# A change to a kernel

A Trainium2 kernel in raw Bass. Each change is traced through the code before it is run; then its result is given, and at the end why.

## The inputs

The reference program's inputs, by name, type and shape:

~~~text
x: float32 [3125, 64]
src: int32 [103125]
dst: int32 [103125]
edge_attr_64: float32 [103125, 64]
L0_gnn_enc_node_w: float32 [64, 64]
L0_gnn_enc_node_b: float32 [64]
L0_gnn_enc_edge_w: float32 [64, 64]
L0_gnn_enc_edge_b: float32 [64]
L0_gnn_ln_g: float32 [4, 64]
L0_gnn_ln_b: float32 [4, 64]
L0_gnn_mlp1_w: float32 [4, 64, 128]
L0_gnn_mlp1_b: float32 [4, 128]
L0_gnn_mlp_ln_g: float32 [4, 128]
L0_gnn_mlp_ln_b: float32 [4, 128]
L0_gnn_mlp2_w: float32 [4, 128, 64]
L0_gnn_mlp2_b: float32 [4, 64]
L0_gnn_t: float32 [4]
~~~

## The kernel

This version passes the check below. Parts that the changes do not touch are left out, as marked.

~~~python
import concourse.bass as bass
from concourse import mybir
from contextlib import ExitStack
P = 128
F = 64
HID = 128
LAYERS = 4
NODES = 3125
EDGES = 103125
NT = -(-NODES // P)
NP_ROWS = NT * P
HALVES = 2
CH = 1024
KT = CH // P
BANK = 512
SLOTS = 3
XS = 4
SQ = 32
NSQ = CH // SQ
FB = F // SQ
NSTORE = P // SQ
EA = -(-EDGES // HALVES)
EB = EDGES - EA
COLS = -(-EA // BANK) * BANK
NCH = -(-COLS // CH)
ROWS = P // HALVES
RC = COLS // ROWS
SKIP = (COLS - EA) // P
BOUNDARY_ROW = NCH * CH * HALVES
ZERO_ROW = BOUNDARY_ROW + 1
TABLE_ROWS = BOUNDARY_ROW + 2
EPS_MSG = 1e-7
LN_EPS = 1e-5
BIG = 1.5e38
FAR = 1 << 20
GROUPS = [(0, 4), (4, 4), (8, 4), (12, 4), (16, 4), (20, 3), (23, 2)]
NG = len(GROUPS)
TG = 4
H0_GROUPS = [(0, 7), (7, 7), (14, 7), (21, 4)]
KEY_SLOTS = 3
KEEP_CHUNKS = 2
KEEP_SLOTS = 2
NKEEP = -(-NCH // KEEP_CHUNKS)
GB = 5
PIECES_1H = NT // GB
SPLIT = 2
PARTS = [(0, SPLIT), (SPLIT, PIECES_1H)]
CHOSEN = [c for c in range(NCH) if c % 2 == 0 and 4 <= c <= 48]
NB1H = len(CHOSEN)
EARLY = NB1H
PART_SCALE = [2.0 ** 14, 2.0 ** 13, 2.0 ** 11, 2.0 ** 7, 2.0 ** -1]
BANK_COLS = HALVES * BANK
SUB = NB1H * BANK_COLS // P
assert ROWS * RC == COLS and sum(n for _, n in GROUPS) == NT and sum(n for _, n in H0_GROUPS) == NT
def width(c):
    return min(CH, COLS - c * CH)
def tiles(c):
    return width(c) // P
def first_tile(c):
    return SKIP if c == 0 else 0
def one_hot_bank(layer, c):
    n = CHOSEN.index(c) if c in CHOSEN else None
    return None if layer == 0 and n is not None and n >= EARLY else n
def built_in(layer, n):
    return layer == (0 if n < EARLY else 1)
def banks_before(layer, n):
    return n if layer == 0 else EARLY + (layer - 1) * NB1H + n
def loads_before(layer, n):
    return n if layer == 1 else EARLY + (layer - 2) * NB1H + n
def gathered_tiles(layer, c):
    return tiles(c) if one_hot_bank(layer, c) is None else BANK // P
def part_of(i):
    return 0 if i < SPLIT else 1
def keep_chunks(b):
    return range(b * KEEP_CHUNKS, min((b + 1) * KEEP_CHUNKS, NCH))
GATHERS_UP_TO = []
# ... lines 77 to 81 left out
def gnn_kernel(nc, x_nodes, x_t, dst_stream, src_tiles, src_banks, attr_t, enc_node_w, enc_node_b, enc_edge_w, enc_edge_b,
# ... lines 83 to 86 left out
    ALU, ACT, AX = mybir.AluOpType, mybir.ActivationFunctionType, mybir.AxisListType
# ... lines 88 to 92 left out
    with ExitStack() as ctx:
        def sb(name, shape, dt=f32):
            return ctx.enter_context(nc.sbuf_tensor(name, shape, dt))
        def slots(name, n, shape, dt=f32):
            return [sb(f"{name}{s}", shape, dt) for s in range(n)]
        def sem(name):
            return ctx.enter_context(nc.semaphore(name))
        def sems(name, n):
            return [sem(f"{name}{s}") for s in range(n)]
# ... lines 102 to 111 left out
        w2_mean = sb("w2_mean", [HID, LAYERS])
        b2_mean = sb("b2_mean", [P, LAYERS])
        g1c = sb("g1c", [HID, LAYERS])
        b1c = sb("b1c", [HID, LAYERS])
        lng = sb("lng", [P, LAYERS, F])
        lnb = sb("lnb", [P, LAYERS, F])
        tcol = sb("tcol", [P, LAYERS])
        keep8 = slots("keep", KEEP_SLOTS, [P, KEEP_CHUNKS * CH], u8)
        one_hot = sb("one_hot", [P, PIECES_1H, GB, BANK_COLS], fp8)
        z_parts = sb("z_parts", [P, NT, 3, F], bf16)
        scale_of = sb("scale_of", [P, NT])
        bit_words = sb("bit_words", [P, GB], i32)
        idx = sb("idx", [P, NCH * KT * HALVES], i32)
# ... lines 125 to 142 left out
        x_sb = sb("x_sb", [P, NT, F])
        z_sb = sb("z_sb", [P, NT, F])
        h_sb = sb("h_sb", [P, NT, F])
        agg = sb("agg", [P, NT, 2 * F])
        shared = sb("shared", [P, 4 * TG * HID + 4 * TG * F])
        def carve(at, n, inner):
            return shared[:, at:at + TG * inner * n].rearrange("p (s t e) -> p s t e", s=n, e=inner)
# ... lines 150 to 153 left out
        BW = BANK_COLS // 4
# ... lines 155 to 162 left out
        sq2 = slots("sq2", 2, [P, TG, F])
        sq3 = [attr[2][:, s * TG * F:(s + 1) * TG * F].rearrange("p (t f) -> p t f", f=F) for s in range(2)]
        zn = slots("zn", 2, [P, TG, F])
        yn = [attr[s][:, 0:TG * F].rearrange("p (t f) -> p t f", f=F) for s in range(2)]
        var1, sd1, rstd1 = (slots(n, 2, [P, TG]) for n in ("var1", "sd1", "rstd1"))
        var2, sd2, rstd2 = (slots(n, 2, [P, TG]) for n in ("var2", "sd2", "rstd2"))
        var3, sd3, rstd3, mean3 = (slots(n, 2, [P, TG]) for n in ("var3", "sd3", "rstd3", "mean3"))
# ... lines 170 to 201 left out
        X = [ctx.enter_context(nc.psum_tensor(f"X{s}", [P, CH], f32)) for s in range(XS)]
# ... lines 203 to 206 left out
        def ends_at(layer):
            return X[(layer + 1) * NCH % XS][0:1, :]
# ... lines 209 to 223 left out
        z_ready, z_stored = sem("z_ready"), sem("z_stored")
# ... lines 225 to 231 left out
        ends_ready, ends_stored = sem("ends_ready"), sem("ends_stored")
        agg_gathered = sems("agg_gathered", NG)
        nb_ready = sem("nb_ready")
        node_step, in_ready, in_t, in_copied = sem("node_step"), sem("in_ready"), sem("in_t"), sem("in_copied")
        hidden_ready, var1_ready, sd1_ready = sem("hidden_ready"), sem("var1_ready"), sem("sd1_ready")
        hid_ready, hid_t, hid_copied, conv_ready = sem("hid_ready"), sem("hid_t"), sem("hid_copied"), sem("conv_ready")
        h_added, h_sq, var2_ready, sd2_ready = sem("h_added"), sem("h_sq"), sem("var2_ready"), sem("sd2_ready")
        zn_ready, y_ready, y_sq, var3_ready, sd3_ready = sem("zn_ready"), sem("y_ready"), sem("y_sq"), sem("var3_ready"), sem("sd3_ready")
        fin_ready, out_stored = sem("fin_ready"), sem("out_stored")
        block = ctx.enter_context(nc.Block())
        N_X, N_DST, N_CONST, N_PARAM = 3, 6, 3, 7
        PREP_CHUNKS = range(1, 1 + NT)
        @block.sync
        def _(sp):
# ... lines 246 to 248 left out
            for h in range(HALVES):
                sp.dma_start(dnow[h * ROWS:(h + 1) * ROWS, :], dst_now[h]).then_inc(dst_landed, 16)
                sp.dma_start(dbef[h * ROWS:(h + 1) * ROWS, :], dst_before[h]).then_inc(dst_landed, 16)
                sp.dma_start(last_i[:, h:h + 1], dst_stream[h:h + 1, COLS:COLS + 1].broadcast_to([P, 1])).then_inc(dst_landed, 16)
            sp.dma_start(idx[:, :], src_tiles).then_inc(idx_landed, 16)
            sp.wait_ge(consts_set, 1)
# ... lines 255 to 257 left out
            def load_attr(g):
                if g >= SLOTS:
                    sp.wait_ge(attr_used, g - SLOTS + 1)
                c = g % NCH
                sp.dma_start(attr[g % SLOTS][:, 0:width(c)], attr_t[c * P:(c + 1) * P, 0:width(c)])\
                    .then_inc(attr_landed[g % SLOTS], 16)
            def load_keep(k):
                layer, b = k // NKEEP, k % NKEEP
                if k >= KEEP_SLOTS:
                    layer_was, b_was = (k - KEEP_SLOTS) // NKEEP, (k - KEEP_SLOTS) % NKEEP
                    sp.wait_ge(pen_ready, layer_was * NCH + keep_chunks(b_was)[-1] + 1)
                at = b * KEEP_CHUNKS * CH
                n = sum(width(c) for c in keep_chunks(b))
                for h in range(HALVES):
                    sp.dma_start(keep8[k % KEEP_SLOTS][h * F:(h + 1) * F, 0:n],
                                 keep_stream[h][:, at:at + n].broadcast_to([F, n])).then_inc(keep_landed[k % KEEP_SLOTS], 16)
            def load_bits(n):
                if n == 0:
                    sp.wait_ge(bits_stored, 16)
                    sp.wait_ge(z_split, 1)
                if n >= 2:
                    sp.wait_ge(built, (n - 1) * PIECES_1H)
                if n >= EARLY:
                    sp.wait_ge(z_split, 2)
                sp.dma_start(bits_now[n % 2].bitcast(u8).rearrange("p (r c) -> p r c", c=BANK_COLS),
                             bits_dram[:, n * BANK_COLS:(n + 1) * BANK_COLS].unsqueeze(0)
                             .broadcast_to([P, PIECES_1H + 1, BANK_COLS])).then_inc(bits_landed[n % 2], 16)
            def store_part(n, part):
                a, b = PARTS[part]
                sp.wait_ge(built, n * PIECES_1H + b)
                sp.dma_start(one_hot_dram[n * P:(n + 1) * P, a:b], one_hot[:, a:b]).then_inc(hot_stored[part], 16)
# ... lines 289 to 366 left out
        def _(pool):
            nc.gpsimd.memset(ident[:, :], 0.0).then_inc(ident_set, 1)
            pool.wait_ge(ident_set, 1)
            nc.gpsimd.affine_select(out=ident[:, :], in_=ident[:, :], compare_op=ALU.not_equal, fill=1.0, base=0,
                                    pattern=[[-1, P]], channel_multiplier=1).then_inc(ident_set, 1)
            nc.gpsimd.iota(node_i[:, :], pattern=[[P, NT]], base=0, channel_multiplier=1).then_inc(pool_set, 1)
            nc.gpsimd.memset(gath[0][:, 0:SKIP * HALVES * F], 0.0).then_inc(pool_set, 1)
            pool.wait_ge(pool_set, 2)
            pool.wait_ge(ident_set, 2)
            def settle():
                pool.sem_inc(settled, 1)
            def gather_keys(i):
                if i == 0:
                    pool.wait_ge(rows_found, 1)
                    pool.wait_ge(keys_stored, 16)
                if i >= KEY_SLOTS:
                    pool.wait_ge(keys_counted, i - KEY_SLOTS + 1)
                settle()
                pool.indirect_dma_start(out=key_rows[i % KEY_SLOTS], out_offset=None, in_=keys_dram,
                                        in_offset=bass.IndirectOffsetOnAxis(ap=row_i[:, i:i + 1], axis=0))\
                    .then_inc(keys_gathered[i % KEY_SLOTS], 16)
            for layer in range(LAYERS):
                if layer == 0:
                    pool.wait_ge(idx_landed, 16)
                    pool.wait_ge(z_stored, 16 * len(H0_GROUPS))
                else:
                    pool.wait_ge(z_stored, 16 * (len(H0_GROUPS) + layer * NG))
                for c in range(NCH):
                    g = layer * NCH + c
                    s = g % SLOTS
                    if g >= SLOTS:
                        pool.wait_ge(x_ready, g - SLOTS + 1)
                    settle()
                    for n in range(first_tile(c) * HALVES, gathered_tiles(layer, c) * HALVES):
                        col = c * KT * HALVES + n
                        pool.indirect_dma_start(out=gath[s][:, n * F:(n + 1) * F], out_offset=None, in_=z_table,
                                                in_offset=bass.IndirectOffsetOnAxis(ap=idx[:, col:col + 1], axis=0))\
                            .then_inc(gathered[s], 16)
                    if layer == 0 and c in PREP_CHUNKS:
                        gather_keys(c - PREP_CHUNKS[0])
                pool.wait_ge(stored[0], 16 * NSTORE * ((layer + 1) * NCH // 2 + ((layer + 1) * NCH) % 2))
                pool.wait_ge(stored[1], 16 * NSTORE * ((layer + 1) * NCH // 2))
                pool.wait_ge(ends_stored, 16 * (layer + 1))
                if layer == 0:
                    pool.wait_ge(zero_stored, 16)
                    pool.wait_ge(pos_ready, 1)
                settle()
                for i, (t0, n) in enumerate(GROUPS):
                    for t in range(t0, t0 + n):
                        pool.indirect_dma_start(out=agg[:, t, :], out_offset=None, in_=rows_table,
                                                in_offset=bass.IndirectOffsetOnAxis(ap=pos_i[:, t:t + 1], axis=0))\
                            .then_inc(agg_gathered[i], 16)
        @block.tensor
        def _(pe):
# ... lines 421 to 432 left out
            def edge_product(layer, c):
                g = layer * NCH + c
                s = g % SLOTS
                pe.wait_ge(attr_landed[s], 16 * (g // SLOTS + 1))
                if g >= XS:
                    pe.wait_ge(num_ready, g - XS + 1)
                for b in range(0, width(c), BANK):
                    last = nc.tensor.matmul(X[g % XS][:, b:b + BANK], enc_edge2[:, :], attr[s][:, b:b + BANK],
                                            start=True, stop=False)
                last.then_inc(attr_used, 1)
            def add_by_one_hot(layer, c, part):
                x = X[(layer * NCH + c) % XS]
# ... lines 445 to 449 left out
                for i in range(*PARTS[part]):
                    if built_in(layer, n):
                        pe.wait_ge(built, n * PIECES_1H + i + 1)
                    for k in range(GB):
                        for third in range(3):
                            for h in range(HALVES):
                                last = nc.tensor.matmul(x[h * F:(h + 1) * F, BANK:CH], z_parts[:, i * GB + k, third, :],
                                                        one_hot[:, i, k, h * BANK:(h + 1) * BANK], start=False,
                                                        stop=(i * GB + k == NT - 1 and third == 2))
                    last.then_inc(used, 1)
            def add_rows(layer, c):
                g = layer * NCH + c
                s = g % SLOTS
                pe.wait_ge(gathered[s], 16 * GATHERS_UP_TO[g])
                for k in range(gathered_tiles(layer, c)):
                    last = nc.tensor.matmul(X[g % XS][:, k * P:(k + 1) * P], gath[s][:, k * P:(k + 1) * P], ident[:, :],
                                            is_transpose=True, start=False, stop=((k + 1) * P % BANK == 0))
                last.then_inc(x_ready, 1)
            def turn_in(q, i, n):
                if q >= 2:
                    pe.wait_ge(in_copied, q - 1)
                for k in range(n):
                    nc.tensor.matmul(in_bank[q % 2][0:F, k * P:(k + 1) * P], z_sb[:, GROUPS[i][0] + k, :], ident[:, :],
                                     is_transpose=True, start=k == 0, stop=False)
                pe.wait_ge(in_ready, q + 1)
                for k in range(n):
                    last = nc.tensor.matmul(in_bank[q % 2][0:F, k * P:(k + 1) * P], node_in[q % 2][:, k, :], ident[:, :],
                                            is_transpose=True, start=False, stop=k == n - 1)
                last.then_inc(in_t, 1)
            def hidden(q, i, n, layer):
                pe.wait_ge(in_copied, q + 1)
                for k in range(n):
                    last = nc.tensor.matmul(hid_bank[q % 2][:, k * HID:(k + 1) * HID], inT[q % 2][:, k * P:(k + 1) * P],
                                            w1[:, layer, :], start=True, stop=True)
                last.then_inc(hidden_ready, 1)
            def turn_hid(q, i, n):
                pe.wait_ge(hid_ready, q + 1)
                for k in range(n):
                    last = nc.tensor.transpose(turn_bank[q % 2][:, k * P:(k + 1) * P], hid[q % 2][:, k, :], ident[:, :])
                last.then_inc(hid_t, 1)
            def convolve(q, i, n, layer):
                pe.wait_ge(hid_copied, q + 1)
                for k in range(n):
                    last = nc.tensor.matmul(conv_bank[q % 2][:, k * F:(k + 1) * F], hidT[q % 2][:, k * P:(k + 1) * P],
                                            w2[:, layer, :], start=True, stop=True)
                last.then_inc(conv_ready, 1)
            for layer in range(LAYERS):
                if layer > 0:
                    pe.wait_ge(h_added, layer * NG)
                edge_product(layer, 0)
                edge_product(layer, 1)
# ... lines 501 to 514 left out
                for n in range(2):
                    last = nc.tensor.matmul(ends_at(layer)[:, (n + 1) * P:(n + 2) * P], state[g % 2][:, n, w - 1:w], ident[:, :],
                                            start=True, stop=True)
                last.then_inc(ends_t, 1)
                pe.wait_ge(ends_ready, layer + 1)
                if layer == 0:
                    pe.wait_ge(weights_ready, 1)
                for i in range(NG + 1):
                    q = layer * NG + i
                    if i < NG:
                        turn_in(q, i, GROUPS[i][1])
                    if i >= 1:
                        turn_hid(q - 1, i - 1, GROUPS[i - 1][1])
                    if i < NG:
                        hidden(q, i, GROUPS[i][1], layer)
                    if i >= 1:
                        convolve(q - 1, i - 1, GROUPS[i - 1][1], layer)
        @block.scalar
        def _(act):
            def penalties(layer, c):
                g = layer * NCH + c
                s = g % SLOTS
                w = width(c)
                k, at = layer * NKEEP + c // KEEP_CHUNKS, c % KEEP_CHUNKS * CH
                act.wait_ge(keep_landed[k % KEEP_SLOTS], 16 * HALVES * (k // KEEP_SLOTS + 1))
                if g >= SLOTS:
                    act.wait_ge(num_ready, g - SLOTS + 1)
                nc.scalar.activation(decay[s][:, 0:w], keep8[k % KEEP_SLOTS][:, at:at + w], ACT.Copy,
                                     scale=BIG, bias=-BIG).then_inc(pen_ready, 1)
            def messages(layer, c):
                g = layer * NCH + c
                s = g % SLOTS
                w = width(c)
                act.wait_ge(x_ready, g + 1)
                if g >= SLOTS:
                    act.wait_ge(weighted, g - SLOTS + 1)
                nc.scalar.activation(msg[s][:, 0:w], X[g % XS][:, 0:w], ACT.Relu, bias=edge_bias[:, :]).then_inc(msg_ready, 1)
                act.wait_ge(msg_ready, g + 1)
                nc.scalar.activation(X[g % XS][:, 0:w], msg[s][:, 0:w], ACT.Copy, scale=tcol[:, layer:layer + 1])\
                    .then_inc(tm_ready, 1)
# ... lines 555 to 567 left out
            def load_part(layer, n, part):
                a, b = PARTS[part]
                act.wait_ge(used, (banks_before(layer, n) - 1) * PIECES_1H + b)
                if layer <= 2:
                    act.wait_ge(hot_stored[part], 16 * (EARLY if layer == 1 else NB1H))
                act.dma_start(one_hot[:, a:b].bitcast(f32), one_hot_dram[n * P:(n + 1) * P, a:b].bitcast(f32)).then_inc(hot_landed[part], 16)
            def denominators(layer, i):
                t, n = GROUPS[i]
                act.wait_ge(agg_gathered[i], 16 * n * (layer + 1))
                nc.scalar.activation(nb[(layer * NG + i) % 2][:, 0:n, :].rearrange("p t (f j) -> p t f j", f=FB),
                                     agg_parts[:, t:t + n, :, 0, :], ACT.Copy, bias=1e-16)\
                    .then_inc(nb_ready, 1)
            def copy_in(q, n):
                act.wait_ge(in_t, q + 1)
                nc.scalar.activation(inT[q % 2][0:F, 0:n * P], in_bank[q % 2][0:F, 0:n * P], ACT.Copy).then_inc(in_copied, 1)
            def square_hidden(q, n):
                act.wait_ge(hidden_ready, q + 1)
                for k in range(n):
                    last = nc.scalar.activation(sq1[q % 2][:, k, :], hid_bank[q % 2][:, k * HID:(k + 1) * HID], ACT.Square,
                                                accum_out=var1[q % 2][:, k:k + 1])
                last.then_inc(var1_ready, 1)
            def deviation(count, ready, var, sd, n, scale, done):
                act.wait_ge(ready, count)
                nc.scalar.activation(sd[:, 0:n], var[:, 0:n], ACT.Sqrt, bias=eps_col[:, :], scale=scale).then_inc(done, 1)
            def copy_hid(q, n, layer):
                act.wait_ge(hid_t, q + 1)
                nc.scalar.activation(hidT[q % 2][:, 0:n * P], turn_bank[q % 2][:, 0:n * P], ACT.Relu,
                                     bias=b1c[:, layer:layer + 1], scale=g1c[:, layer:layer + 1]).then_inc(hid_copied, 1)
            def square_h(q, t, n):
                act.wait_ge(h_added, q + 1)
                nc.scalar.activation(sq2[q % 2][:, 0:n, :], h_sb[:, t:t + n, :], ACT.Square).then_inc(h_sq, 1)
            def write_z(q, t, n):
                act.wait_ge(zn_ready, q + 1)
                nc.scalar.activation(z_sb[:, t:t + n, :], zn[q % 2][:, 0:n, :], ACT.Relu).then_inc(z_ready, 1)
            def square_y(i, n):
                act.wait_ge(y_ready, i + 1)
                nc.scalar.activation(sq3[i % 2][:, 0:n, :], yn[i % 2][:, 0:n, :], ACT.Square).then_inc(y_sq, 1)
            for i, (t, n) in enumerate(H0_GROUPS):
                act.wait_ge(h0_ready, i + 1)
                nc.scalar.activation(z_sb[:, t:t + n, :], h0_bank[i][:, 0:n * F].rearrange("p (t f) -> p t f", f=F), ACT.Copy)\
                    .then_inc(h0_copied, 1)
            act.wait_ge(consts_landed, 16 * N_CONST)
            act.wait_ge(consts_set, 5)
            for layer in range(LAYERS):
                for c in range(NCH):
                    if c == 0:
                        penalties(layer, 0)
                        if layer == 0:
                            act.wait_ge(t_landed, 16)
                    messages(layer, c)
                    exponents(layer, c)
                    if c < NCH - 1:
                        penalties(layer, c + 1)
                    if layer > 0:
                        for part in range(len(PARTS)):
                            n = -1 if c == 0 else one_hot_bank(layer, c + 2 - part)
                            if n is not None and n + 1 < NB1H and not built_in(layer, n + 1):
                                load_part(layer, n + 1, part)
                act.wait_ge(ends_shifted, layer + 1)
                nc.scalar.activation(ends_exp[:, :], ends_shift[:, :], ACT.Exp).then_inc(ends_exped, 1)
                g, c = layer * NCH + NCH - 1, NCH - 1
                act.wait_ge(rows_ready, g + 1)
                n = NSQ if layer == 0 else width(c) // SQ
                for a in range(NSTORE // 2, NSTORE):
# ... lines 632 to 634 left out
                if layer == 0:
                    act.wait_ge(params_landed, 16 * N_PARAM)
                denominators(layer, 0)
                for i in range(NG + 3):
                    q = layer * NG + i
                    if 1 <= i <= NG:
                        deviation(q, var1_ready, var1[(q - 1) % 2], sd1[(q - 1) % 2], GROUPS[i - 1][1], 1.0 / HID, sd1_ready)
                    if i < NG:
                        copy_in(q, GROUPS[i][1])
                    if 2 <= i <= NG + 1:
                        square_h(q - 2, *GROUPS[i - 2])
                    if 1 <= i <= NG:
                        copy_hid(q - 1, GROUPS[i - 1][1], layer)
                    if 2 <= i <= NG + 1:
                        deviation(q - 1, var2_ready, var2[(q - 2) % 2], sd2[(q - 2) % 2], GROUPS[i - 2][1], 1.0 / F, sd2_ready)
                    if i + 1 < NG:
                        denominators(layer, i + 1)
                    if layer < LAYERS - 1:
                        if 2 <= i <= NG + 1:
                            write_z(q - 2, *GROUPS[i - 2])
                    elif i >= 3:
                        square_y(i - 3, GROUPS[i - 3][1])
                        deviation(i - 2, var3_ready, var3[(i - 3) % 2], sd3[(i - 3) % 2], GROUPS[i - 3][1], 1.0 / F, sd3_ready)
                    if i < NG:
                        square_hidden(q, GROUPS[i][1])
        @block.vector
        def _(dve):
            v = nc.vector
            class Steps:
                def __init__(self, s, n=0):
                    self.s, self.n = s, n
                def mark(self, ins):
                    self.n += 1
                    ins.then_inc(self.s, 1)
                def wait(self):
                    dve.wait_ge(self.s, self.n)
                def link(self, ins):
                    self.mark(ins)
                    self.wait()
            v.memset(enc_edge2[:, :], 0.0).then_inc(consts_set, 1)
            v.memset(ones[:, :], 1.0).then_inc(consts_set, 1)
# ... lines 676 to 713 left out
            def turn_state(layer, c, q, done):
                g = layer * NCH + c
                w = width(c)
                v.transpose(rows[g % 2][:, 0:w // SQ, q, :], state[g % 2][:, q, 0:w].rearrange("p (b j) -> p b j", j=SQ))\
                    .then_inc(done, 1)
# ... lines 719 to 764 left out
            def softmax_sums(layer, c):
                if c == NCH - 1:
                    numerator_sums(layer, c - 1)
                running_max(layer, c)
                if c == NCH - 1:
                    ends_maxima(layer)
                if 0 < c < NCH - 1:
                    numerator_sums(layer, c - 1)
                denominator_sums(layer, c)
                if c == NCH - 1:
                    numerator_sums(layer, c)
            def split_z(layer):
                if layer == 0:
                    dve.wait_ge(h0_copied, len(H0_GROUPS))
                    dve.wait_ge(prep, p.n)
                else:
                    dve.wait_ge(z_ready, layer * NG)
                d = Steps(split_steps, layer * 4)
                d.link(v.tensor_tensor(z_rest, z_sb[:, :, :], scale_of[:, :].unsqueeze(2).broadcast_to([P, NT, F]), ALU.mult))
                d.link(v.tensor_copy(z_parts[:, :, 0, :], z_rest))
                d.link(v.tensor_tensor(z_rest, z_rest, z_parts[:, :, 0, :], ALU.subtract))
                d.link(v.tensor_copy(z_parts[:, :, 1, :], z_rest))
                v.tensor_tensor(z_parts[:, :, 2, :], z_rest, z_parts[:, :, 1, :], ALU.subtract).then_inc(z_split, 1)
            def find_bits():
                dve.wait_ge(banks_landed, 16)
                d = Steps(bits_steps)
                d.mark(v.tensor_single_scalar(lane_i32, src_i, P - 1, ALU.bitwise_and))
                d.link(v.tensor_single_scalar(blk_i, src_i, P.bit_length() - 1, ALU.arith_shift_right))
                d.mark(v.tensor_copy(bits[:, PIECES_1H, :], lane_i32))
                d.link(v.tensor_copy(blk, blk_i))
                d.link(v.tensor_scalar(five, blk, float(GB), None, ALU.is_ge))
                for i in range(2, PIECES_1H):
                    d.link(v.scalar_tensor_tensor(out=five, in0=blk, scalar=float(i * GB), in1=five, op0=ALU.is_ge, op1=ALU.add))
                d.link(v.scalar_tensor_tensor(out=blk, in0=five, scalar=float(-GB), in1=blk, op0=ALU.mult, op1=ALU.add))
                d.link(v.memset(power, 4.0))
                for k in range(1, GB):
                    d.link(v.tensor_scalar(factor, blk, float(k), 1.0, ALU.is_ge, ALU.add))
                    d.link(v.tensor_tensor(power, power, factor, ALU.mult))
                for i in range(PIECES_1H):
                    ins = v.scalar_tensor_tensor(out=bits[:, i, :], in0=five, scalar=float(i), in1=power,
                                                 op0=ALU.is_equal, op1=ALU.mult)
                    if i < PIECES_1H - 1:
                        d.link(ins)
                    else:
                        ins.then_inc(bits_ready, 1)
            def build_masks(n):
                dve.wait_ge(bits_landed[n % 2], 16 * (n // 2 + 1))
                d = Steps(build_steps, 2 * n)
                d.link(v.tensor_scalar(lane_mask.bitcast(u8), lane_bytes[n % 2], node_f[:, 0:1], 255.0, ALU.is_equal, ALU.mult))
                d.link(v.tensor_tensor(lane_bits.rearrange("p (k c) -> p k c", k=GB),
                                       lane_mask.bitcast(i32).unsqueeze(1).broadcast_to([P, GB, BW]),
                                       bit_words[:, :].unsqueeze(2).broadcast_to([P, GB, BW]), ALU.bitwise_and))
            def build_part(layer, n, part):
                a, b = PARTS[part]
                if n > 0:
                    dve.wait_ge(used, (banks_before(layer, n) - 1) * PIECES_1H + b)
                    dve.wait_ge(hot_stored[part], 16 * n)
                for i in range(a, b):
                    v.tensor_tensor(one_hot[:, i].rearrange("p k c -> p (k c)").bitcast(i32).rearrange("p (k c) -> p k c", k=GB),
                                    lane_bits.rearrange("p (k c) -> p k c", k=GB),
                                    bits_words[n % 2][:, i * BW:(i + 1) * BW].unsqueeze(1).broadcast_to([P, GB, BW]), ALU.bitwise_and)\
                        .then_inc(built, 1)
            def count_keys(i):
                dve.wait_ge(keys_gathered[i % KEY_SLOTS], 16 * (i // KEY_SLOTS + 1))
                if i > 0:
                    dve.wait_ge(keys_counted, i)
                v.tensor_scalar(junk[:, :], key_rows[i % KEY_SLOTS], query[:, i:i + 1], None, ALU.is_le, ALU.add,
                                accum_out=cnt_le[:, i:i + 1]).then_inc(counted_le, 1)
                dve.wait_ge(counted_le, i + 1)
                v.tensor_scalar(junk[:, :], key_rows[i % KEY_SLOTS], query[:, i:i + 1], None, ALU.is_equal, ALU.add,
                                accum_out=cnt_eq[:, i:i + 1]).then_inc(keys_counted, 1)
            def find_positions():
                dve.wait_ge(keys_counted, NT)
# ... lines 838 to 853 left out
            def centre_weights():
                dve.wait_ge(params_landed, 16 * N_PARAM)
                m = Steps(centred)
                m.mark(v.tensor_reduce(out=w1_mean[:, :], in_=w1[:, :, :], op=ALU.add, axis=AX.X))
                m.mark(v.tensor_reduce(out=w2_mean[:, :], in_=w2[:, :, :], op=ALU.add, axis=AX.X))
                m.link(v.tensor_reduce(out=b2_mean[:, :], in_=b2[:, :, :], op=ALU.add, axis=AX.X))
                m.mark(v.tensor_scalar(w1_mean[:, :], w1_mean[:, :], 1.0 / HID, None, ALU.mult))
                m.mark(v.tensor_scalar(w2_mean[:, :], w2_mean[:, :], 1.0 / F, None, ALU.mult))
                m.link(v.tensor_scalar(b2_mean[:, :], b2_mean[:, :], 1.0 / F, None, ALU.mult))
                m.mark(v.tensor_tensor(w1[:, :, :], w1[:, :, :], w1_mean[:, :].unsqueeze(2).broadcast_to([F + 1, LAYERS, HID]),
                                       ALU.subtract))
                m.mark(v.tensor_tensor(w2[:, :, :], w2[:, :, :], w2_mean[:, :].unsqueeze(2).broadcast_to([HID, LAYERS, F]),
                                       ALU.subtract))
# ... lines 867 to 870 left out
            def ends_maxima(layer):
                at = ends_at(layer)
                dve.wait_ge(ends_t, 2 * layer + 1)
                ns.mark(v.tensor_copy(ends[:, 0:F], at[:, 0:F]))
                ns.link(v.tensor_scalar(ends[:, F:P], at[:, F:P], pen_same[0:1, :], None, ALU.add))
                ns.link(v.tensor_tensor(ends_max[:, :], ends[:, 0:F], ends[:, F:P], ALU.max))
                ns.mark(v.tensor_tensor(ends_shift[:, 0:F], ends[:, 0:F], ends_max[:, :], ALU.subtract))
                v.tensor_tensor(ends_shift[:, F:P], ends[:, F:P], ends_max[:, :], ALU.subtract).then_inc(ends_shifted, 1)
            def merge_ends(layer):
                at = ends_at(layer)
                dve.wait_ge(ends_t, 2 * layer + 2)
                dve.wait_ge(ends_exped, layer + 1)
                ns.mark(v.tensor_tensor(ends_w[:, 0, :], at[:, P:2 * P], ends_exp[:, :], ALU.mult))
                ns.link(v.tensor_tensor(ends_w[:, 1, :], at[:, 2 * P:3 * P], ends_exp[:, :], ALU.mult))
                v.tensor_tensor(ends_row[:, :, :, :].rearrange("o f q j -> o q f j"),
                                ends_w[:, :, 0:F].rearrange("o q (f j) -> o q f j", f=FB),
                                ends_w[:, :, F:P].rearrange("o q (f j) -> o q f j", f=FB), ALU.add).then_inc(ends_ready, 1)
            def root(count, ready, sd, rstd, n):
                dve.wait_ge(ready, count)
                ns.link(v.reciprocal(rstd[:, 0:n], sd[:, 0:n]))
            def scaled(dst, src, rstd, n, size):
                return v.tensor_tensor(dst, src, rstd[:, 0:n].unsqueeze(2).broadcast_to([P, n, size]), ALU.mult)
            def nodes(layer):
                final = layer == LAYERS - 1
                for i in range(NG + 4 if final else NG + 2):
                    q = layer * NG + i
                    if i < NG:
                        t, n = GROUPS[i]
                        s = q % 2
                        dve.wait_ge(nb_ready, q + 1)
                        dve.wait_ge(agg_gathered[i], 16 * n * (layer + 1))
                        ns.mark(v.reciprocal(nb[s][:, 0:n, :], nb[s][:, 0:n, :]))
                        inverted = ns.n
                    if 1 <= i <= NG:
                        m, r = GROUPS[i - 1][1], (q - 1) % 2
                    if i < NG:
                        dve.wait_ge(node_step, inverted)
                        v.tensor_tensor(node_in[s][:, 0:n, :].rearrange("p t (f j) -> p t f j", f=FB), agg_parts[:, t:t + n, :, 1, :],
                                        nb[s][:, 0:n, :].rearrange("p t (f j) -> p t f j", f=FB), ALU.mult).then_inc(in_ready, 1)
                    if 1 <= i <= NG:
                        root(q, sd1_ready, sd1[r], rstd1[r], m)
                        scaled(hid[r][:, 0:m, :], hid_bank[r][:, 0:m * HID].rearrange("p (k e) -> p k e", k=m), rstd1[r], m, HID)\
                            .then_inc(hid_ready, 1)
                    if 2 <= i <= NG + 1:
                        (t2, n2), s2 = GROUPS[i - 2], (q - 2) % 2
                        dve.wait_ge(conv_ready, q - 1)
                        v.tensor_tensor(h_sb[:, t2:t2 + n2, :], h_sb[:, t2:t2 + n2, :],
                                        conv_bank[s2][:, 0:n2 * F].rearrange("p (t f) -> p t f", f=F), ALU.add).then_inc(h_added, 1)
                    if 2 <= i <= NG + 1:
                        dve.wait_ge(h_sq, q - 1)
                        v.tensor_reduce(out=var2[s2][:, 0:n2], in_=sq2[s2][:, 0:n2, :], op=ALU.add, axis=AX.X)\
                            .then_inc(var2_ready, 1)
                    if final and i >= 3 and i - 3 < NG:
                        n3, s3 = GROUPS[i - 3][1], (i - 3) % 2
                        dve.wait_ge(y_sq, i - 2)
                        v.tensor_reduce(out=var3[s3][:, 0:n3], in_=sq3[s3][:, 0:n3, :], op=ALU.add, axis=AX.X)\
                            .then_inc(var3_ready, 1)
                    if 2 <= i <= NG + 1:
                        root(q - 1, sd2_ready, sd2[s2], rstd2[s2], n2)
                        z = zn[s2][:, 0:n2, :]
                        ns.link(scaled(z, h_sb[:, t2:t2 + n2, :], rstd2[s2], n2, F))
                        ns.link(v.tensor_tensor(z, z, lng[:, layer:layer + 1, :].broadcast_to([P, n2, F]), ALU.mult))
                        last = v.tensor_tensor(z, z, lnb[:, layer:layer + 1, :].broadcast_to([P, n2, F]), ALU.add)
                        if not final:
                            last.then_inc(zn_ready, 1)
                        else:
                            ns.link(last)
                            y, s4 = yn[(i - 2) % 2][:, 0:n2, :], (i - 2) % 2
                            if i == 2:
                                dve.wait_ge(nodes_landed, 16)
                            ns.link(v.scalar_tensor_tensor(out=z, in0=z, scalar=0.0, in1=x_sb[:, t2:t2 + n2, :],
                                                           op0=ALU.max, op1=ALU.add))
                            ns.link(v.tensor_reduce(out=mean3[s4][:, 0:n2], in_=z, op=ALU.add, axis=AX.X))
                            ns.link(v.tensor_scalar(mean3[s4][:, 0:n2], mean3[s4][:, 0:n2], 1.0 / F, None, ALU.mult))
                            v.tensor_tensor(y, z, mean3[s4][:, 0:n2].unsqueeze(2).broadcast_to([P, n2, F]), ALU.subtract)\
                                .then_inc(y_ready, 1)
                    if final and i >= 3 and i - 3 < NG:
                        (t3, n3), s3 = GROUPS[i - 3], (i - 3) % 2
                        root(i - 2, sd3_ready, sd3[s3], rstd3[s3], n3)
                        dve.wait_ge(y_ready, i - 2)
                        scaled(x_sb[:, t3:t3 + n3, :], yn[s3][:, 0:n3, :], rstd3[s3], n3, F).then_inc(fin_ready, 1)
            find_bits()
            dve.wait_ge(bits_stored, 16)
            p.link(v.memset(state[1][:, :, width(NCH - 1) - 1:width(NCH - 1)], 0.0))
            for layer in range(LAYERS):
                split_z(layer)
                for c in range(NCH):
# ... lines 958 to 971 left out
                    elif c == 0:
                        dve.wait_ge(h_added, layer * NG)
                        ns.link(v.tensor_tensor(h_sb[:, :, :], h_sb[:, :, :], b2[:, layer:layer + 1, :].broadcast_to([P, NT, F]),
                                                ALU.add))
                merge_ends(layer)
                nodes(layer)
def kernel(x, src, dst, edge_attr_64, L0_gnn_enc_node_w, L0_gnn_enc_node_b, L0_gnn_enc_edge_w, L0_gnn_enc_edge_b,
# ... lines 979 to 983 left out
    def arr(a):
        return np.asarray(a)
# ... lines 986 to 988 left out
    def streams(a, front):
        s = np.zeros((HALVES, front + COLS) + a.shape[1:], a.dtype)
        s[0, front + COLS - EA:] = a[:EA]
        s[1, front + COLS - EB:] = a[EA:][::-1]
        return s
    def chunked(a):
        s = np.zeros((HALVES, NCH * CH) + a.shape[2:], a.dtype)
        s[:, :COLS] = a
        return s.reshape((HALVES, NCH) + ((CH,) if a.ndim > 2 else (KT, P)) + a.shape[2:])
# ... lines 998 to 1028 left out
    args = [nc.dram_tensor(k, a.shape, mybir.dt.from_np(a.dtype), kind="ExternalInput").ap() for k, a in arrays.items()]
    f32 = mybir.dt.float32
    args.append(nc.dram_tensor("z_table", (NP_ROWS, F), f32).ap())
    args.append(nc.dram_tensor("rows_table", (TABLE_ROWS, 2 * F), f32).ap())
    args.append(nc.dram_tensor("keep_dram", (HALVES, COLS), mybir.dt.uint8).ap())
    args.append(nc.dram_tensor("keys_dram", (P, RC), f32).ap())
    args.append(nc.dram_tensor("bits_dram", (PIECES_1H + 1, NB1H * BANK_COLS), mybir.dt.uint8).ap())
    args.append(nc.dram_tensor("one_hot_dram", (NB1H * P, PIECES_1H, GB, BANK_COLS), mybir.dt.float8e5).ap())
    args.append(nc.dram_tensor("y_out", (NODES, F), f32, kind="ExternalOutput").ap())
# ... lines 1038 to 1041 left out
~~~

## The check

Each version is built for the chip and then run in the instruction-level simulator with its race detector on. The run must end, and the outputs must be finite and agree with the reference within bounds. A version can fail by a data race, a semaphore race, a deadlock, NaN or inf, wrong values, a read of memory that it has not written, or a refusal by the build. The simulator fills memory that was never written with NaN and refuses most reads of bytes that still belong to an earlier tile. The race detector takes semaphore waits and drains, with what follows from them, as order. Queue order serves between TensorE's matmuls and transposes, except in the row-tile case below; on another engine it does not order a compute instruction's write after an earlier compute instruction's read, whatever the distance. It also counts as data races, when nothing orders them, two engines on one PSUM bank and 32-partition quadrant, reads included; two matmuls from different row tiles of one tiling mode into one bank and quadrant; and two Pool instructions in which different Q7 cores both read or both write the same 16 partitions, the cores being counted from each operand's start partition. A wait on an engine's compute instruction covers its earlier compute instructions. Most reads of SBUF or PSUM bytes last written under another tensor's name are refused, padding included.

## Change 1, to the kernel above

~~~diff
--- before.py
+++ after.py
@@ -33,7 +33,7 @@
 LN_EPS = 1e-5
 BIG = 1.5e38
 FAR = 1 << 20
-GROUPS = [(0, 4), (4, 4), (8, 4), (12, 4), (16, 4), (20, 3), (23, 2)]
+GROUPS = [(0, 3), (3, 4), (7, 4), (11, 4), (15, 4), (19, 4), (23, 2)]
 NG = len(GROUPS)
 TG = 4
 H0_GROUPS = [(0, 7), (7, 7), (14, 7), (21, 4)]
@@ -115,6 +115,7 @@
         b1c = sb("b1c", [HID, LAYERS])
         lng = sb("lng", [P, LAYERS, F])
         lnb = sb("lnb", [P, LAYERS, F])
+        lnb_minus = sb("lnb_minus", [P, LAYERS, F])
         tcol = sb("tcol", [P, LAYERS])
         keep8 = slots("keep", KEEP_SLOTS, [P, KEEP_CHUNKS * CH], u8)
         one_hot = sb("one_hot", [P, PIECES_1H, GB, BANK_COLS], fp8)
@@ -235,8 +236,8 @@
         node_step, in_ready, in_t, in_copied = sem("node_step"), sem("in_ready"), sem("in_t"), sem("in_copied")
         hidden_ready, var1_ready, sd1_ready = sem("hidden_ready"), sem("var1_ready"), sem("sd1_ready")
         hid_ready, hid_t, hid_copied, conv_ready = sem("hid_ready"), sem("hid_t"), sem("hid_copied"), sem("conv_ready")
-        h_added, h_sq, var2_ready, sd2_ready = sem("h_added"), sem("h_sq"), sem("var2_ready"), sem("sd2_ready")
-        zn_ready, y_ready, y_sq, var3_ready, sd3_ready = sem("zn_ready"), sem("y_ready"), sem("y_sq"), sem("var3_ready"), sem("sd3_ready")
+        h_added, var2_ready, sd2_ready = sem("h_added"), sem("var2_ready"), sem("sd2_ready")
+        y_ready, var3_ready, sd3_ready, rstd3_ready = sem("y_ready"), sem("var3_ready"), sem("sd3_ready"), sem("rstd3_ready")
         fin_ready, out_stored = sem("fin_ready"), sem("out_stored")
         block = ctx.enter_context(nc.Block())
         N_X, N_DST, N_CONST, N_PARAM = 3, 6, 3, 7
@@ -465,12 +466,13 @@
                     last = nc.tensor.matmul(X[g % XS][:, k * P:(k + 1) * P], gath[s][:, k * P:(k + 1) * P], ident[:, :],
                                             is_transpose=True, start=False, stop=((k + 1) * P % BANK == 0))
                 last.then_inc(x_ready, 1)
-            def turn_in(q, i, n):
+            def turn_z(q, i, n):
                 if q >= 2:
                     pe.wait_ge(in_copied, q - 1)
                 for k in range(n):
                     nc.tensor.matmul(in_bank[q % 2][0:F, k * P:(k + 1) * P], z_sb[:, GROUPS[i][0] + k, :], ident[:, :],
                                      is_transpose=True, start=k == 0, stop=False)
+            def turn_in(q, n):
                 pe.wait_ge(in_ready, q + 1)
                 for k in range(n):
                     last = nc.tensor.matmul(in_bank[q % 2][0:F, k * P:(k + 1) * P], node_in[q % 2][:, k, :], ident[:, :],
@@ -519,10 +521,13 @@
                 pe.wait_ge(ends_ready, layer + 1)
                 if layer == 0:
                     pe.wait_ge(weights_ready, 1)
+                turn_z(layer * NG, 0, GROUPS[0][1])
                 for i in range(NG + 1):
                     q = layer * NG + i
+                    if i + 1 < NG:
+                        turn_z(q + 1, i + 1, GROUPS[i + 1][1])
                     if i < NG:
-                        turn_in(q, i, GROUPS[i][1])
+                        turn_in(q, GROUPS[i][1])
                     if i >= 1:
                         turn_hid(q - 1, i - 1, GROUPS[i - 1][1])
                     if i < NG:
@@ -593,15 +598,16 @@
                 act.wait_ge(hid_t, q + 1)
                 nc.scalar.activation(hidT[q % 2][:, 0:n * P], turn_bank[q % 2][:, 0:n * P], ACT.Relu,
                                      bias=b1c[:, layer:layer + 1], scale=g1c[:, layer:layer + 1]).then_inc(hid_copied, 1)
-            def square_h(q, t, n):
-                act.wait_ge(h_added, q + 1)
-                nc.scalar.activation(sq2[q % 2][:, 0:n, :], h_sb[:, t:t + n, :], ACT.Square).then_inc(h_sq, 1)
-            def write_z(q, t, n):
-                act.wait_ge(zn_ready, q + 1)
-                nc.scalar.activation(z_sb[:, t:t + n, :], zn[q % 2][:, 0:n, :], ACT.Relu).then_inc(z_ready, 1)
             def square_y(i, n):
                 act.wait_ge(y_ready, i + 1)
-                nc.scalar.activation(sq3[i % 2][:, 0:n, :], yn[i % 2][:, 0:n, :], ACT.Square).then_inc(y_sq, 1)
+                for k in range(n):
+                    last = nc.scalar.activation(sq3[i % 2][:, k, :], yn[i % 2][:, k, :], ACT.Square, accum_out=var3[i % 2][:, k:k + 1])
+                last.then_inc(var3_ready, 1)
+            def write_out(i, t, n):
+                act.wait_ge(rstd3_ready, i + 1)
+                for k in range(n):
+                    last = nc.scalar.activation(x_sb[:, t + k, :], yn[i % 2][:, k, :], ACT.Copy, scale=rstd3[i % 2][:, k:k + 1])
+                last.then_inc(fin_ready, 1)
             for i, (t, n) in enumerate(H0_GROUPS):
                 act.wait_ge(h0_ready, i + 1)
                 nc.scalar.activation(z_sb[:, t:t + n, :], h0_bank[i][:, 0:n * F].rearrange("p (t f) -> p t f", f=F), ACT.Copy)\
@@ -642,21 +648,18 @@
                     if i < NG:
                         copy_in(q, GROUPS[i][1])
                     if 2 <= i <= NG + 1:
-                        square_h(q - 2, *GROUPS[i - 2])
+                        deviation(q - 1, var2_ready, var2[(q - 2) % 2], sd2[(q - 2) % 2], GROUPS[i - 2][1], 1.0 / F, sd2_ready)
                     if 1 <= i <= NG:
                         copy_hid(q - 1, GROUPS[i - 1][1], layer)
-                    if 2 <= i <= NG + 1:
-                        deviation(q - 1, var2_ready, var2[(q - 2) % 2], sd2[(q - 2) % 2], GROUPS[i - 2][1], 1.0 / F, sd2_ready)
                     if i + 1 < NG:
                         denominators(layer, i + 1)
-                    if layer < LAYERS - 1:
-                        if 2 <= i <= NG + 1:
-                            write_z(q - 2, *GROUPS[i - 2])
-                    elif i >= 3:
+                    if layer == LAYERS - 1 and i >= 3:
                         square_y(i - 3, GROUPS[i - 3][1])
                         deviation(i - 2, var3_ready, var3[(i - 3) % 2], sd3[(i - 3) % 2], GROUPS[i - 3][1], 1.0 / F, sd3_ready)
                     if i < NG:
                         square_hidden(q, GROUPS[i][1])
+                    if layer == LAYERS - 1 and i >= 3:
+                        write_out(i - 3, *GROUPS[i - 3])
         @block.vector
         def _(dve):
             v = nc.vector
@@ -857,6 +860,7 @@
                 m.mark(v.tensor_reduce(out=w1_mean[:, :], in_=w1[:, :, :], op=ALU.add, axis=AX.X))
                 m.mark(v.tensor_reduce(out=w2_mean[:, :], in_=w2[:, :, :], op=ALU.add, axis=AX.X))
                 m.link(v.tensor_reduce(out=b2_mean[:, :], in_=b2[:, :, :], op=ALU.add, axis=AX.X))
+                m.mark(v.tensor_scalar(lnb_minus[:, :, :], lnb[:, :, :], -1.0, None, ALU.mult))
                 m.mark(v.tensor_scalar(w1_mean[:, :], w1_mean[:, :], 1.0 / HID, None, ALU.mult))
                 m.mark(v.tensor_scalar(w2_mean[:, :], w2_mean[:, :], 1.0 / F, None, ALU.mult))
                 m.link(v.tensor_scalar(b2_mean[:, :], b2_mean[:, :], 1.0 / F, None, ALU.mult))
@@ -892,7 +896,7 @@
                 return v.tensor_tensor(dst, src, rstd[:, 0:n].unsqueeze(2).broadcast_to([P, n, size]), ALU.mult)
             def nodes(layer):
                 final = layer == LAYERS - 1
-                for i in range(NG + 4 if final else NG + 2):
+                for i in range(NG + 3 if final else NG + 2):
                     q = layer * NG + i
                     if i < NG:
                         t, n = GROUPS[i]
@@ -917,38 +921,40 @@
                         v.tensor_tensor(h_sb[:, t2:t2 + n2, :], h_sb[:, t2:t2 + n2, :],
                                         conv_bank[s2][:, 0:n2 * F].rearrange("p (t f) -> p t f", f=F), ALU.add).then_inc(h_added, 1)
                     if 2 <= i <= NG + 1:
-                        dve.wait_ge(h_sq, q - 1)
-                        v.tensor_reduce(out=var2[s2][:, 0:n2], in_=sq2[s2][:, 0:n2, :], op=ALU.add, axis=AX.X)\
-                            .then_inc(var2_ready, 1)
+                        dve.wait_ge(h_added, q - 1)
+                        for k in range(n2):
+                            last = v.scalar_tensor_tensor(out=sq2[s2][:, k, :], in0=h_sb[:, t2 + k, :], scalar=1.0, in1=h_sb[:, t2 + k, :],
+                                                          op0=ALU.mult, op1=ALU.mult, accum_out=var2[s2][:, k:k + 1])
+                        last.then_inc(var2_ready, 1)
                     if final and i >= 3 and i - 3 < NG:
                         n3, s3 = GROUPS[i - 3][1], (i - 3) % 2
-                        dve.wait_ge(y_sq, i - 2)
-                        v.tensor_reduce(out=var3[s3][:, 0:n3], in_=sq3[s3][:, 0:n3, :], op=ALU.add, axis=AX.X)\
-                            .then_inc(var3_ready, 1)
+                        dve.wait_ge(sd3_ready, i - 2)
+                        v.reciprocal(rstd3[s3][:, 0:n3], sd3[s3][:, 0:n3]).then_inc(rstd3_ready, 1)
                     if 2 <= i <= NG + 1:
                         root(q - 1, sd2_ready, sd2[s2], rstd2[s2], n2)
                         z = zn[s2][:, 0:n2, :]
-                        ns.link(scaled(z, h_sb[:, t2:t2 + n2, :], rstd2[s2], n2, F))
-                        ns.link(v.tensor_tensor(z, z, lng[:, layer:layer + 1, :].broadcast_to([P, n2, F]), ALU.mult))
-                        last = v.tensor_tensor(z, z, lnb[:, layer:layer + 1, :].broadcast_to([P, n2, F]), ALU.add)
+                        for k in range(n2):
+                            ns.mark(v.scalar_tensor_tensor(out=zn[s2][:, k, :], in0=h_sb[:, t2 + k, :], scalar=rstd2[s2][:, k:k + 1],
+                                                           in1=lng[:, layer, :], op0=ALU.mult, op1=ALU.mult))
+                        ns.wait()
                         if not final:
-                            last.then_inc(zn_ready, 1)
+                            ns.link(v.tensor_tensor(z, z, lnb_minus[:, layer:layer + 1, :].broadcast_to([P, n2, F]), ALU.max))
+                            v.tensor_tensor(z_sb[:, t2:t2 + n2, :], z, lnb[:, layer:layer + 1, :].broadcast_to([P, n2, F]), ALU.add)\
+                                .then_inc(z_ready, 1)
                         else:
-                            ns.link(last)
-                            y, s4 = yn[(i - 2) % 2][:, 0:n2, :], (i - 2) % 2
+                            ns.link(v.tensor_tensor(z, z, lnb[:, layer:layer + 1, :].broadcast_to([P, n2, F]), ALU.add))
+                            s4 = (i - 2) % 2
                             if i == 2:
                                 dve.wait_ge(nodes_landed, 16)
-                            ns.link(v.scalar_tensor_tensor(out=z, in0=z, scalar=0.0, in1=x_sb[:, t2:t2 + n2, :],
-                                                           op0=ALU.max, op1=ALU.add))
-                            ns.link(v.tensor_reduce(out=mean3[s4][:, 0:n2], in_=z, op=ALU.add, axis=AX.X))
+                            for k in range(n2):
+                                ns.mark(v.scalar_tensor_tensor(out=zn[s2][:, k, :], in0=zn[s2][:, k, :], scalar=0.0, in1=x_sb[:, t2 + k, :],
+                                                               op0=ALU.max, op1=ALU.add, accum_out=mean3[s4][:, k:k + 1]))
+                            ns.wait()
                             ns.link(v.tensor_scalar(mean3[s4][:, 0:n2], mean3[s4][:, 0:n2], 1.0 / F, None, ALU.mult))
-                            v.tensor_tensor(y, z, mean3[s4][:, 0:n2].unsqueeze(2).broadcast_to([P, n2, F]), ALU.subtract)\
+                            if i >= 4:
+                                dve.wait_ge(fin_ready, i - 3)
+                            v.tensor_tensor(yn[s4][:, 0:n2, :], z, mean3[s4][:, 0:n2].unsqueeze(2).broadcast_to([P, n2, F]), ALU.subtract)\
                                 .then_inc(y_ready, 1)
-                    if final and i >= 3 and i - 3 < NG:
-                        (t3, n3), s3 = GROUPS[i - 3], (i - 3) % 2
-                        root(i - 2, sd3_ready, sd3[s3], rstd3[s3], n3)
-                        dve.wait_ge(y_ready, i - 2)
-                        scaled(x_sb[:, t3:t3 + n3, :], yn[s3][:, 0:n3, :], rstd3[s3], n3, F).then_inc(fin_ready, 1)
             find_bits()
             dve.wait_ge(bits_stored, 16)
             p.link(v.memset(state[1][:, :, width(NCH - 1) - 1:width(NCH - 1)], 0.0))
~~~

### Trace

1. The hunks, in order.
 - `GROUPS` becomes (0,3),(3,4),(7,4),(11,4),(15,4),(19,4),(23,2).
 - `lnb_minus` [P, LAYERS, F] is added in SBUF.
 - `h_sq`, `zn_ready` and `y_sq` go; `rstd3_ready` comes.
 - `turn_in` splits into `turn_z` (in_bank, z_sb, wait on in_copied) and `turn_in` (wait on in_ready).
 - PE loop: `turn_z` runs one group ahead.
 - ACT: `square_h` and `write_z` go; `square_y` writes var3 by accum_out; `write_out` writes x_sb.
 - ACT loop: the sd2 deviation moves before `copy_hid`, and `write_out` comes last.
 - `centre_weights` gains the `lnb_minus` product.
 - DVE `nodes`: NG + 3 trips in the final layer; squares of h, rstd3, z and z_sb are rewritten; a wait on fin_ready is added; the old final scaling is removed.

2. GROUPS. 3+4+4+4+4+4+2 = 25 = NT, the starts are contiguous and the largest is 4 = TG, so NG stays 7. `agg_gathered[i]` is waited at `16 * n * (layer + 1)` from the same list that issues the gathers. The counts agree.

3. PE run-ahead. Does `turn_z(q + 1)` block on a copy that needs it? It waits for `in_copied, q`, which is `copy_in(q-1)`; that needs `in_t` = q, from `turn_in(q-1)` one trip earlier. Layer 0: turn_z(0) and turn_z(1) wait for nothing, turn_in(0) waits for in_ready 1; on trip 1 turn_z(2) waits for in_copied 1, already on its way. Middle trip, layer 1, i=3, q=10: turn_z(11) waits for in_copied 10, given by copy_in(9). Last: i=5 runs turn_z for group 6; i=6 and i=7 run none. At layer 1's start turn_z(7) needs 6 and turn_z(8) needs 7, both from layer 0. No cycle.

4. Two accumulation groups are now open, in in_bank[0] and in_bank[1]. Does the second `start` clear the first's bits? The Trainium skill's PSUM page says the clear covers one 2 KiB bank in the written quadrants. Each in_bank slot takes up to 4*128 = 512 fp32 columns, a full bank, so two such slots cannot share one. Within a slot only k == 0 starts, and the later transposes accumulate or overwrite as before. The declarations of in_bank, hid_bank, turn_bank and conv_bank are left out; X has 4 × 2 = 8 banks, enough for eight separate views.

5. Can the early in_bank write touch an X bank still in use? Both first turn_z calls follow `pe.wait_ge(ends_ready, layer + 1)`. merge_ends gives that after DVE's last softmax work and after its reads of ends_at, and earlier DVE instructions are covered. Later, the in_copied wait orders the reuse of a slot after its reader. conv_bank reuse at i: the wait on hid_ready in turn_hid(q-1) puts PE past DVE's trip i-1, which includes the earlier h_sb add.

6. z_sb now has DVE as its node-phase writer. Readers before the overwrite: PE turn_z(q-2) precedes convolve(q-2), and DVE waits for `conv_ready, q - 1`. The DMA store of the old z finished before Pool's gathers (`z_stored`), and those lead to agg_gathered, which DVE waits for. split_z's own read is followed by `d.link`. Readers after it: split_z waits for `z_ready, layer * NG`, seven increments per layer; PE's next turn_z is after ends_ready, a later DVE event. The DMA store lines are left out, but the z_ready count is unchanged.

7. z_ready used to vouch for ACT work before split_z. Is an ACT access now uncovered, should z_rest lie in `shared`? The last root waits for sd2_ready of group 6, given by ACT at i=8. Every ACT instruction of the node phase, the last square_hidden at i=6 included, precedes it. PE's reads of hid and hidT are covered by the last conv_ready. Covered.

8. Sum of squares. DVE adds to h_sb with `.then_inc(h_added, 1)` and then waits for `h_added, q - 1`: for layer 0, i=2 that is 1, its own add. Four (three for group 0) instructions write separate var2 columns; the last one gives var2_ready. ACT waits for q-1 = 1. Reuse of var2[s2] two trips on follows root's wait on sd2_ready. Reuse of sd2 follows var2_ready, issued after the earlier linked reciprocal. sq2 is now written by DVE alone, with links between. `out`, `in0` and `in1` are fp32 in SBUF with [P, 64] shapes. The builder must take accum_out on scalar_tensor_tensor and sum with add; the printed lines do not settle that, and tensor_scalar's accum_out is a different form. It remains a small doubt.

9. ACT order. Does moving sd2 ahead of copy_hid wait in a circle? At i=3 DVE reaches var2_ready after in_ready, hid_ready, conv_ready and h_added. It needs sd1_ready (first on ACT's trip) and convolve(q-2), which needs copy_hid(q-2) from ACT's trip 2. None needs copy_hid(q-1). No cycle.

10. z arithmetic. `zn = h * rstd * lng`, then `ns.wait()` covers all marks. max(z, -b) + b equals relu(z + b), so relu is kept. zn is reused two trips later, after several links. `lnb_minus` is written once in centre_weights after `params_landed`, and the following `m.link` waits past it; its reads come in nodes, after further DVE waits. Part of centre_weights is left out, but the Steps object counts its own mark.

11. Final layer. i=2: y index 0 gives y_ready 1. ACT i=3: square_y(0) waits for 1, writes three var3 columns and gives var3_ready 1; deviation waits for 1 and gives sd3_ready 1. DVE i=3 has already given var2_ready, waits for sd3_ready 1 and gives rstd3_ready 1. ACT's square_hidden depends only on PE; write_out(0) then waits for rstd3_ready 1. DVE i=4 waits for fin_ready 1 before writing yn[0], after ACT's trip 3. DVE i=8 waits for fin_ready 5, index 4. i=9 does the reciprocal of index 6 and ACT write_out(6); fin_ready ends at 7. No circular wait.

12. Reuse there. rstd3[0] at i=9 overwrites index 4's, whose reader gave fin_ready 5, waited for at i=8; i=8 over index 3 has fin_ready 4 from i=7. var3 and sd3 reuse on ACT follows write_out's rstd3_ready wait, which follows sd3_ready. sq3 reuse follows the var3_ready wait. x_sb is overwritten by ACT after rstd3_ready, later than DVE's residual read. mean3 is rewritten after intervening links. `ACT.Copy` with a [P, 1] scale is the form that `messages` uses.

13. Next-layer ACT work after the lost zn_ready wait: penalties has its own num_ready wait, and messages waits for x_ready, which follows z_stored and z_ready. PE's first edge_product still waits for h_added, after every node-phase PSUM reader.

14. Space: lnb_minus adds 4*64*4 = 1024 bytes per partition. The total cannot be formed, as many tensors are left out; the visible ones are large, so a small risk stays.

15. Forecast: no printed line yields a race, a cycle or a wrong count. The riskiest new access is the early turn_z into in_bank with a second group open, closed by `pe.wait_ge(in_copied, q - 1)` and full-bank slots. Remaining doubts are the unseen bank views, the space and the accumulating form. A pass is expected.

Verdict before the run: it passes the check (chance of passing: 82 in 100).

### Result

The version passed the check. It also gave the right result on a Trainium2 chip.

## Why change 1 passed

A near version failed with a data race:

~~~text
RaceCondition: Single-core race (core 0)
WRITE(attr0) without proper synchronization with prior op READ(attr0) which is Activation instruction #1803, but this WRITE is only synchronized with Activation instructions through #1798.
Prior Instruction I-31404 : ACT Activation wait:S[rstd3_ready]>=1 out=[dt.float32@x_sb_set:[[1600, 128], [1, 64]]] in=[dt.float32@attr0_set:[[1024, 128], [1, 64]], 0, dt.float32@rstd30_set:[[4, 128], [1, 1]], 0] func=ActivationFunctionType.Copy 
[cut]
~~~

From that version to this one:

~~~diff
--- before.py
+++ after.py
@@ -944,14 +944,15 @@
                         else:
                             ns.link(v.tensor_tensor(z, z, lnb[:, layer:layer + 1, :].broadcast_to([P, n2, F]), ALU.add))
+                            s4 = (i - 2) % 2
                             if i == 2:
                                 dve.wait_ge(nodes_landed, 16)
                             for k in range(n2):
                                 ns.mark(v.scalar_tensor_tensor(out=zn[s2][:, k, :], in0=zn[s2][:, k, :], scalar=0.0, in1=x_sb[:, t2 + k, :],
-                                                               op0=ALU.max, op1=ALU.add, accum_out=mean3[s2][:, k:k + 1]))
+                                                               op0=ALU.max, op1=ALU.add, accum_out=mean3[s4][:, k:k + 1]))
                             ns.wait()
-                            ns.link(v.tensor_scalar(mean3[s2][:, 0:n2], mean3[s2][:, 0:n2], 1.0 / F, None, ALU.mult))
+                            ns.link(v.tensor_scalar(mean3[s4][:, 0:n2], mean3[s4][:, 0:n2], 1.0 / F, None, ALU.mult))
                             if i >= 4:
                                 dve.wait_ge(fin_ready, i - 3)
-                            v.tensor_tensor(yn[s2][:, 0:n2, :], z, mean3[s2][:, 0:n2].unsqueeze(2).broadcast_to([P, n2, F]), ALU.subtract)\
+                            v.tensor_tensor(yn[s4][:, 0:n2, :], z, mean3[s4][:, 0:n2].unsqueeze(2).broadcast_to([P, n2, F]), ALU.subtract)\
                                 .then_inc(y_ready, 1)
             find_bits()
~~~

The easiest place to break is the final layer's reuse of `yn`, which is `attr[s]`. ACT's `square_y` and `write_out` index it by the group number from 0, as `yn[i % 2]`. DVE's `sq2`, `var2`, `rstd2` and `zn` use `s2 = (q - 2) % 2`, where q includes `layer * NG`. In the final layer that offset is 3 * 7 = 21, which is odd, so `s2` is 1 for group 0 and 0 for group 1.

The near version wrote `yn[s2]`. At i = 3 DVE wrote group 1 into attr0 with no `fin_ready` wait, since that starts at `if i >= 4`. ACT's `write_out(0)` reads attr0 after `rstd3_ready` 1. The message names that read (`S[rstd3_ready]>=1`, attr0, rstd30) and a WRITE(attr0). The printed part does not name the writer, but of the lines that differ only the `yn[s2]` subtract writes an attr tensor.

This version sets `s4 = (i - 2) % 2`. Group 0 goes to `yn[0]` and group 1 to `yn[1]`. The first reuse of slot 0 is at i = 4, where `dve.wait_ge(fin_ready, i - 3)` waits for 1, the end of `write_out(0)`. At i = 8 it waits for 5, the end of `write_out(4)`. The rule that a read needs a wait before another engine's overwrite comes from the check and the message; the parity comes from the code.

The trace in hindsight. Step 11 decided it: it put `yn[0]` behind `fin_ready` 1 at i = 4 and recounted 5 at i = 8 correctly. It took the slot as given and never set `s4` against `s2`, whose parity is reversed by 21; step 15 named `turn_z` as the riskiest access.

Step 8, "Four (three for group 0)", is false: group 6, (23,2), has two. Step 11, "square_hidden depends only on PE", is false: PE's `hidden` follows `turn_hid`, which waits for DVE's `hid_ready`. DVE gives that before its `sd3_ready` wait, so there is still no cycle.

The result settles the doubts about `accum_out`, space and the bank views. Steps 4, 6, 10 and 14 met left-out lines.

To carry over. When a buffer is reused across engines and some slots are indexed by a running count and others by a per-layer index, compute both parities in the layer concerned, and check that the reuse wait counts the reader of that very slot.
